# A change to a kernel

A Trainium2 kernel in Tile for eight cores. Each change is traced through the code before it is run; then its result is given, and at the end why.

## The inputs

From the reference program:

~~~python
kernel_name = 'mk_sandwich_d1_jaxref_r8_7fdab2'
~~~

The reference program's inputs, by name, type and shape, before any split over the cores:

~~~text
L0_attn_x: bfloat16 [16, 256, 128]
L0_attn_W_attn: bfloat16 [384, 128]
L0_attn_W_proj: bfloat16 [128, 128]
L0_attn_lora_attn_A: bfloat16 [128, 64]
L0_attn_lora_attn_B: bfloat16 [64, 384]
L0_attn_lora_proj_A: bfloat16 [128, 64]
L0_attn_lora_proj_B: bfloat16 [64, 128]
L0_attn_bn_gamma: bfloat16 [384]
L0_attn_bn_beta: bfloat16 [384]
L0_ffn_gate_w: bfloat16 [16, 128]
L0_ffn_Wg: bfloat16 [16, 512, 128]
L0_ffn_Wu: bfloat16 [16, 512, 128]
L0_ffn_Wd: bfloat16 [16, 128, 512]
L0_ffn_Sg: bfloat16 [256, 128]
L0_ffn_Su: bfloat16 [256, 128]
L0_ffn_Sd: bfloat16 [128, 256]
~~~

## The kernel

This version passes the check below. Parts that the changes do not touch are left out, as marked.

~~~python
import numpy as np
import ml_dtypes
import concourse.bass as bass
from concourse import mybir
BF = mybir.dt.bfloat16
F32 = mybir.dt.float32
I32 = mybir.dt.int32
U32 = mybir.dt.uint32
F16 = mybir.dt.float16
A = mybir.AluOpType
ACT = mybir.ActivationFunctionType
X = mybir.AxisListType.X
G = [list(range(8))]
ALL = ("core_a", "core_b", "hbm")
EPS = 1e-5
NP = 5
def input_shard_spec():
    return {
        "L0_attn_x": (ALL, None, None),
        "L0_ffn_Wg": (ALL, None, None),
        "L0_ffn_Wu": (ALL, None, None),
        "L0_ffn_Wd": (ALL, None, None),
    }
def _consts():
    bf = {}
    fp = {}
    hf = {}
    p = np.arange(128)
    e, k, c = p // 64, (p % 64) // 4, p % 4
    col = np.arange(32)
    bf["cmask"] = np.where(p[None, :] <= p[:, None], 0.0, -1e30)
    bf["ones"] = np.ones((128, 128))
    bf["tri"] = (p[:, None] < p[None, :]).astype(np.float32)
    bf["off"] = np.full((128, 4), -16.5)
    mD = ((e[:, None] == col[None] // 16) & (k[:, None] == col[None] % 16)).astype(np.float32)
    bf["mD"] = np.concatenate([mD, np.zeros((128, 1))], axis=1)
    bf["mA"] = -0.5 * bf["mD"]
    hf["ident"] = np.eye(128)
    for h in range(2):
        rep = np.zeros((128, 128))
        for q in range(128):
            for v in range(2):
                rep[(2 * c[q] + h) * 4 + v * 2 + e[q], q] = 1
        hf["rep%d" % h] = rep
    for r in range(4):
        hf["rr%d" % r] = ((p[:, None] == p[None, :] % 32) & (p[None, :] // 32 == r)).astype(np.float32)
    j32 = np.arange(32)
    hf["iota16"] = np.tile(np.repeat(np.arange(16) * 32, 32)[None], (128, 1))
    hf["iota32"] = np.tile(np.repeat(np.arange(32) - 15.5, 32)[None], (128, 1))
    hf["tval"] = np.tile((32 * p[:, None] + j32[None] - 2048), (1, 16))
    sel = np.zeros((128, 2))
    sel[0, 0] = 1
    sel[64, 1] = 1
    fp["sel"] = sel
    w = [16.0 ** -(i + 1) for i in range(NP)]
    fp["thr0"] = (k * w[0])[:, None]
    for i in range(NP - 1):
        own = (e[:, None] == col[None] // 16) & (col[None] % 16 > 0)
        fp["wt%d" % i] = np.concatenate([np.where(own, w[i], 0.0), np.zeros((128, 1))], axis=1)
        fp["dd%d" % i] = (-k * (w[i] - w[i + 1]))[:, None]
    for n in range(2):
        own = (col[None] // 16 == n) & (col[None] % 16 > 0) & (p[:, None] >= 0)
        fp["wl%d" % n] = np.concatenate([np.where(own, w[NP - 1], 0.0), np.zeros((128, 1))], axis=1)
    fp["one"] = np.ones((128, 32))
    return bf, fp, hf
def _pack(d, dt):
    offs, cols, o = {}, [], 0
    for k, v in d.items():
        offs[k] = (o, v.shape[1])
        cols.append(v)
        o += v.shape[1]
    return offs, np.concatenate(cols, axis=1).astype(dt)
def kernel(tc, ins, outs):
    nc = tc.nc
    V, S, P, T = nc.vector, nc.scalar, nc.gpsimd, nc.tensor
    ET = mybir.EngineType
    bfd, fpd, hfd = _consts()
    boff, barr = _pack(bfd, ml_dtypes.bfloat16)
    foff, farr = _pack(fpd, np.float32)
    hoff, harr = _pack(hfd, np.float16)
    hcd = nc.inline_tensor(harr, name="chf")
    idd = nc.inline_tensor(np.eye(128).astype(ml_dtypes.bfloat16), name="cid")
    bcd = nc.inline_tensor(barr, name="cbf")
    fcd = nc.inline_tensor(farr, name="cfp")
    x = ins["L0_attn_x"]
    out = outs[0]
    with tc.sbuf_pool(name="s", bufs=1) as sp, tc.psum_pool(name="ps", bufs=1) as pp, tc.tile_pool(
        name="dr", bufs=1, space=bass.MemoryType.DRAM
    ) as dp, tc.manual_schedule(engines={ET.PE, ET.Activation, ET.DVE, ET.Pool}):
        def sb(shape, dt, name):
            return sp.tile(shape, dt, name=name)
        def ps(name, shape, dt=F32):
            return pp.tile(shape, dt, name=name, tag="ps", bufs=8)
        def sync_dep(inst, on, reason):
            tc.add_manual_dep(inst, on.ins.name, mybir.DependencyInfo(mybir.DependencyClass.Sync, mybir.DependencyReason.DATA), reason=reason)
# ... lines 96 to 98 left out
        S.dma_start(out=idt[:], in_=idd[:])
        ident = idt[:]
        S.dma_start(out=la[:, 0, :], in_=ins["L0_attn_lora_attn_A"][:])
        S.dma_start(out=lb[:, 0:384], in_=ins["L0_attn_lora_attn_B"][:])
        S.preload_act_table_set("natural_log_exp_and_others")
        xt = sb([128, 4, 128], BF, "xt")
        for b in range(2):
            nc.sync.dma_start(out=xt[:, 2 * b : 2 * b + 2], in_=x[b].rearrange("(t p) d -> p t d", p=128))
        w3 = sb([128, 384], BF, "w3")
        nc.sync.dma_start(out=w3[:], in_=ins["L0_attn_W_attn"].rearrange("(i b) c -> i (b c)", b=3))
# ... lines 109 to 123 left out
        late.append(nc.sync.dma_start(out=gb[:, 0, :], in_=ins["L0_attn_bn_gamma"].rearrange("(b p) -> p b", p=128)))
        late.append(nc.sync.dma_start(out=gb[:, 1, :], in_=ins["L0_attn_bn_beta"].rearrange("(b p) -> p b", p=128)))
        late = []
        wgn = sb([128, 2, 2, 4, 128], BF, "wgn")
        late.append(nc.sync.dma_start(out=wgn[:, 0], in_=ins["L0_ffn_Wg"].rearrange("e (c i) d -> i e c d", i=128)))
        late.append(nc.sync.dma_start(out=wgn[:, 1], in_=ins["L0_ffn_Wu"].rearrange("e (c i) d -> i e c d", i=128)))
        wdn = sb([128, 2, 512], BF, "wdn")
        late.append(nc.sync.dma_start(out=wdn[:], in_=ins["L0_ffn_Wd"].rearrange("e d i -> d e i")))
        ch = sb(list(harr.shape), F16, "ch")
        late.append(nc.sync.dma_start(out=ch[:], in_=hcd[:]))
        cf = sb(list(farr.shape), F32, "cf")
        late.append(nc.sync.dma_start(out=cf[:], in_=fcd[:]))
        hD = dp.tile([4096, 128], BF, name="hD")
        eD = [dp.tile([4096, 128], BF, name="eD%d" % e) for e in range(2)]
# ... lines 138 to 141 left out
        def B(n):
            o, w = boff[n]
            return cb[:, o : o + w]
        def F(n):
            o, w = foff[n]
            return cf[:, o : o + w]
        def H(n):
            o, w = hoff[n]
            return ch[:, o : o + w]
        epsc = sb([128, 1], F32, "epsc")
        V.memset(epsc[:], EPS)
        def stats(src, n, name):
            st = sb([128, n, 6], F32, name + "st")
            mv = sb([128, n, 2], F32, name + "mv")
            for i in range(n):
                V.bn_stats(out=st[:, i, :], in_=src(i))
            for i in range(n):
                V.bn_aggr(out=mv[:, i, :], in_=st[:, i, :])
            return mv
        def rsqrt(var_ap, n, name, bias):
            ln = sb([128, n], F32, name + "ln")
            rs = sb([128, n], F32, name + "rs")
            S.activation(out=ln[:], in_=var_ap, func=ACT.Ln, bias=bias)
            S.activation(out=rs[:], in_=ln[:], func=ACT.Exp, scale=-0.5)
            return rs
        def warm(n):
            w_ = ps("warm", [128, 512])
            for _ in range(n):
                T.matmul(w_[:], lhsT=zt[:, 0:128], rhs=zt[:, 0:512], start=True, stop=True)
# ... lines 171 to 183 left out
        def ln1(b):
            for i in range(2):
                t = 2 * b + i
                V.tensor_scalar(out=xn[:, t, :], in0=xt[:, t, :], scalar1=mv1[b][:, i, 0:1], scalar2=rs1[b][:, i : i + 1], op0=A.subtract, op1=A.mult)
                T.transpose(xnT_p[b][:, i, :], xn[:, t, :], ident)
        wT_p = ps("wT_p", [128, 3, 128])
        wT = sb([128, 384], BF, "wT")
        def wm(b):
            T.matmul(wT_p[:, b, :], lhsT=w3[:, b * 128 : (b + 1) * 128], rhs=ident, start=True, stop=False)
            T.matmul(wT_p[:, b, :], lhsT=lb[:, b * 128 : (b + 1) * 128], rhs=laT[:, 0, :], start=False, stop=True)
        ln1(0)
        S.copy(out=xnT[:, 0:256], in_=xnT_p[0][:].rearrange("p a b -> p (a b)"))
# ... lines 196 to 199 left out
        S.copy(out=wT[:].rearrange("c (i b) -> c b i", b=3), in_=wT_p[:])
        V.tensor_copy(out=xnT[:, 256:512], in_=xnT_p[1][:].rearrange("p a b -> p (a b)"))
# ... lines 202 to 207 left out
        with tc.collective(replica_groups=G, shared_outs=[bsa[:]], sems=1) as cc:
            inc = cc.remote_dma_broadcast_einops(bsa[:], bst[:], remote_sem=cc.sems[0], repeat="R p f -> S p R f")
            cc.wait_inc(cc.sems[0], inc, acquire=[bsa[:]])
        laT_q = ps("laT_q", [64, 128], BF)
        T.transpose(laT_q[:], la[:, 1, :], ident)
        S.copy(out=laT[:, 1, :], in_=laT_q[:])
# ... lines 214 to 219 left out
        S.copy(out=wmT[:], in_=wmT_p[:])
        gwT = sb([128, 16], BF, "gwT")
        S.copy(out=gwT[:], in_=gwT_p[:])
# ... lines 223 to 225 left out
        S.copy(out=w2T[:], in_=w2_p[:])
# ... lines 227 to 231 left out
        S.copy(out=sT[:].rearrange("p a b -> p (a b)"), in_=t_[:].rearrange("p a b -> p (a b)"))
# ... lines 233 to 236 left out
        S.copy(out=sdT[:], in_=t_[:])
# ... lines 238 to 246 left out
        S.activation(out=bln[:], in_=bmv[:, :, 1], func=ACT.Ln, bias=epsc[:])
        S.activation(out=brs[:], in_=bln[:], func=ACT.Exp, scale=-0.5)
        V.tensor_tensor(out=bbi[:], in0=bmv[:, :, 0], in1=gb[:, 0, :], op=A.mult)
        V.tensor_tensor(out=bbi[:], in0=bbi[:], in1=brs[:], op=A.mult)
        V.tensor_tensor(out=bsc[:], in0=gb[:, 0, :], in1=brs[:], op=A.mult)
        V.tensor_tensor(out=bbi[:], in0=gb[:, 1, :], in1=bbi[:], op=A.subtract)
# ... lines 253 to 258 left out
        S.activation(out=vT[:], in_=xa[2][:], func=ACT.Identity, scale=bsc[:, 2:3], bias=bbi[:, 2:3])
        scale = 128.0 ** -0.5
# ... lines 261 to 279 left out
        V.tensor_copy(out=v2[:], in_=v2_p[:])
# ... lines 281 to 284 left out
        x1 = sb([128, 4, 128], F32, "x1")
# ... lines 286 to 299 left out
        V.scalar_tensor_tensor(out=el2[:], in0=l[:], scalar=EPS, in1=l[:], op0=A.mult, op1=A.mult)
        wT_all = sb([128, 2, 2, 512], BF, "wT_all")
        wdT = sb([128, 2, 4, 128], BF, "wdT")
        def prep_t(n):
            t_ = ps("tw%d" % n, [128, 4, 128], BF)
            for c in range(4):
                T.transpose(t_[:, c, :], wgn[:, n // 2, n % 2, c, :] if n < 4 else wdn[:, n - 4, c * 128 : (c + 1) * 128], ident)
            return t_
        def prep_c(n, t_):
            S.copy(out=wT_all[:, n // 2, n % 2, :] if n < 4 else wdT[:, n - 4].rearrange("p a b -> p (a b)"), in_=t_[:].rearrange("p a b -> p (a b)"))
# ... lines 310 to 312 left out
        def bn(k, b):
            for i in range(2):
                V.bn_stats(out=st[k][b][:, i, :], in_=z_p[b][:, i, :] if k == 0 else xp[:, 2 * b + i, :])
        def ag(k, b):
            for i in range(2):
                V.bn_aggr(out=mv[k][b][:, i, :], in_=st[k][b][:, i, :])
            if k == 0:
                hb = slice(b * 2, b * 2 + 2)
                V.tensor_tensor(out=el2[:, hb], in0=el2[:, hb], in1=mv[0][b][:, :, 1], op=A.add)
                rs2[b] = rsqrt(el2[:, hb], 2, "l2%d" % b, 0.0)
            else:
                rs3[b] = rsqrt(mv[1][b][:, :, 1], 2, "l3%d" % b, epsc[:])
        def xpo(b):
            for i in range(2):
                V.scalar_tensor_tensor(out=xp[:, 2 * b + i, :], in0=z_p[b][:, i, :], scalar=rs2[b][:, i : i + 1], in1=xt[:, 2 * b + i, :], op0=A.mult, op1=A.add)
        lg = ps("lg", [128, 4, 16])
        def ho(b, eng):
            hT_p = ps("hT_p%d" % b, [128, 2, 128], BF)
            for i in range(2):
                t = 2 * b + i
                V.tensor_scalar(out=h[:, t, :], in0=xp[:, t, :], scalar1=mv[1][b][:, i, 0:1], scalar2=rs3[b][:, i : i + 1], op0=A.subtract, op1=A.mult)
                T.transpose(hT_p[:, i, :], h[:, t, :], ident)
            eng(out=hT[:, b * 256 : b * 256 + 256], in_=hT_p[:].rearrange("p a b -> p (a b)"))
            for i in range(2):
                t = 2 * b + i
                T.matmul(lg[:, t, :], lhsT=hT[:, t * 128 : (t + 1) * 128], rhs=gwT[:], start=True, stop=True)
        bn(0, 0)
        ag(0, 0)
# ... lines 341 to 348 left out
        xpo(1)
        ho(0, S.copy)
        w2, w3_ = prep_t(2), prep_t(3)
        bn(1, 1)
# ... lines 353 to 356 left out
        for b in range(2):
            m2r = sb([128, 2], F32, "m2r%d" % b)
            P.tensor_tensor(out=m2r[:], in0=mv[0][b][:, :, 0], in1=rs2[b][:], op=A.mult)
            for i in range(2):
                t = 2 * b + i
                P.tensor_scalar(out=x1[:, t, :], in0=xp[:, t, :], scalar1=m2r[:, i : i + 1], scalar2=0.0, op0=A.subtract, op1=A.add)
        gm = sb([128, 4], F32, "gm")
        V.reduce_max(out=gm[:], in_=lg[:], axis=X)
        ge = sb([128, 4, 16], F32, "ge")
        V.tensor_tensor(out=ge[:], in0=lg[:], in1=gm[:].unsqueeze(2).to_broadcast([128, 4, 16]), op=A.subtract)
        S.activation(out=ge[:], in_=ge[:], func=ACT.Exp)
        gs = sb([128, 4], F32, "gs")
        V.reduce_sum(out=gs[:], in_=ge[:], axis=X)
        V.reciprocal(out=gs[:], in_=gs[:])
        g2 = sb([128, 32, 2, 2], F16, "g2")
        gn = sb([128, 32, 2], F32, "gn")
        V.tensor_tensor(out=gn[:].rearrange("p (t s) a -> p t (s a)", t=4), in0=ge[:], in1=gs[:].unsqueeze(2).to_broadcast([128, 4, 16]), op=A.mult)
        V.tensor_copy(out=g2[:, :, 0, :], in_=gn[:])
        V.tensor_tensor(out=g2[:, :, 1, :], in0=gn[:], in1=g2[:, :, 0, :], op=A.subtract)
        scT_p = [ps("scT_p%d" % i, [32, 256], F16) for i in range(2)]
        for i in range(4):
            T.transpose(scT_p[i // 2][:, (i % 2) * 128 : (i % 2) * 128 + 128], g2[:, 8 * i : 8 * i + 8].rearrange("p s v a -> p (s v a)"), H("ident"))
        scT = sb([32, 512], F16, "scT")
        S.copy(out=scT[:, 0:256], in_=scT_p[0][:])
        V.tensor_copy(out=scT[:, 256:512], in_=scT_p[1][:])
        xr = sb([32, 512], F16, "xr")
        xrv = xr[:].rearrange_multi_partition("(r a) f -> r a f", r=8)
        with tc.collective(replica_groups=G, shared_outs=[xr[:]], sems=1) as cc:
            inc = cc.remote_dma_broadcast_einops(xrv, scT[:], remote_sem=cc.sems[0], rearrange="R (S a) f -> S R a f")
            cc.wait_inc(cc.sems[0], inc, acquire=[xr[:]])
        w4, w5 = prep_t(4), prep_t(5)
        prep_c(4, w4)
        prep_c(5, w5)
        sD = dp.tile([32, 512], F16, name="sD")
        nc.sync.dma_start(out=sD[:], in_=xr[:])
        sth = sb([128, 2, 2, 32], F16, "sth")
        for v in range(2):
            for a in range(2):
                nc.sync.dma_start(out=sth[:, v, a, :], in_=sD[:].rearrange("(r v a) (p j) -> v a r p j", v=2, a=2, j=32)[v, a])
        Xh = [ps("Xh%d" % i, [128, 512]) for i in range(2)]
        for i in (1, 0):
            T.matmul(Xh[i][:], lhsT=H("rep%d" % i)[0:32, :], rhs=xr[:], start=True, stop=True)
        cD = sb([128, 1], BF, "cD")
        cA = sb([128, 1], BF, "cA")
        jD = sb([128, 512], BF, "jD")
        jA = sb([128, 512], BF, "jA")
        jF = sb([128, 33], F32, "jF")
        need = 511.5 - 2048.0
        thr = F("thr0")
        lo = sb([128, 2], F32, "lo")
        lo_p = ps("lo_p", [128, 2])
        for i in range(NP):
            last = i == NP - 1
            with nc.allow_low_precision(reason="counts are small integers"):
                S.activation(out=jA[:], in_=Xh[1][:], func=ACT.Sign, scale=-1.0, bias=thr, accum_out=cA[:])
                V.tensor_scalar(out=jD[:], in0=Xh[0][:], scalar1=thr, scalar2=-256.0, op0=A.is_ge, op1=A.add, accum_out=cD[:])
            if last:
                T.matmul(lo_p[:], lhsT=thr.to_broadcast([128, 128]), rhs=F("sel"), start=True, stop=True)
                for e in range(2):
                    V.tensor_copy(out=F("wl%d" % e)[:, 32:33], in_=lo_p[:, e : e + 1])
            else:
                P.tensor_tensor(out=F("wt%d" % i)[:, 32:33], in0=thr, in1=F("dd%d" % i), op=A.add)
            if i == 3:
                with tc.collective(replica_groups=G, shared_outs=[hD[:]], sems=1) as cc:
                    inc = cc.remote_dma_broadcast_einops(hD[:], h[:], remote_sem=cc.sems[0], repeat="R p t d -> S (R t p) d")
                    cc.wait_inc(cc.sems[0], inc, acquire=[hD[:]])
            cn = ps("cn%d" % i, [128, 33])
            T.matmul(cn[:], lhsT=cA[:].to_broadcast([128, 128]), rhs=B("mA"), start=True, stop=False)
            T.matmul(cn[:], lhsT=cD[:].to_broadcast([128, 128]), rhs=B("mD"), start=False, stop=True)
            if last:
                for e in range(2):
                    V.scalar_tensor_tensor(out=jF[:], in0=cn[:], scalar=need, in1=F("wl%d" % e), op0=A.is_ge, op1=A.mult, accum_out=lo[:, e : e + 1])
            else:
                thr = sb([128, 1], F32, "thr%d" % i)[:]
                V.scalar_tensor_tensor(out=jF[:], in0=cn[:], scalar=need, in1=F("wt%d" % i), op0=A.is_ge, op1=A.mult, accum_out=thr)
        stok = sb([128, 2, 32], F32, "stok")
        P.tensor_tensor(out=stok[:], in0=sth[:, 0], in1=sth[:, 1], op=A.add)
        stw = sb([128, 2, 32], F32, "stw")
        P.tensor_scalar(out=stw[:], in0=stok[:], scalar1=16.0 ** -NP, scalar2=0.0, op0=A.subtract, op1=A.add)
        w16 = sb([128, 2, 32], F16, "w16")
        P.tensor_scalar(out=w16[:], in0=stok[:], scalar1=1024.0, scalar2=0.0, op0=A.mult, op1=A.add)
        bs_p = ps("bs_p", [128, 2, 2])
        T.matmul(bs_p[:].rearrange("p a b -> p (a b)"), lhsT=B("ones")[0:1, :], rhs=B("off")[0:1, :], start=True, stop=False)
        sg_p = [[ps("sg_p%d" % c, [128, 512]), ps("su_p%d" % c, [128, 512])] for c in range(2)]
        def shared_in(c):
            for m in range(2):
                T.matmul(sg_p[c][m][:], lhsT=sT[:, m, c * 128 : (c + 1) * 128], rhs=hT[:], start=True, stop=True)
        shared_in(0)
        rt = sb([128, 2, 2], BF, "rt")
        mk = sb([128, 2, 2, 32], F32, "mk")
        with nc.allow_low_precision(reason="counts are small integers"):
            for e in range(2):
                V.tensor_scalar(out=mk[:, 0, e, :], in0=stw[:, e, :], scalar1=lo[:, e : e + 1], scalar2=0.0, op0=A.is_ge, op1=A.add, accum_out=rt[:, 0, e : e + 1])
            for e in range(2):
                V.scalar_tensor_tensor(out=mk[:, 1, e, :], in0=stok[:, e, :], scalar=lo[:, e : e + 1], in1=mk[:, 0, e, :], op0=A.is_ge, op1=A.subtract, accum_out=rt[:, 1, e : e + 1])
        T.matmul(bs_p[:, 1, :], lhsT=B("ones"), rhs=rt[:, 0, :], start=False, stop=False)
        T.matmul(bs_p[:].rearrange("p a b -> p (a b)"), lhsT=B("tri"), rhs=rt[:].rearrange("p a b -> p (a b)"), start=False, stop=True)
        cs = sb([128, 2, 2, 32], F32, "cs")
        for k in range(2):
            for e in range(2):
                V.tensor_tensor_scan(out=cs[:, k, e, :], data0=F("one"), data1=mk[:, k, e, :], initial=bs_p[:, k, e : e + 1], op0=A.mult, op1=A.add)
        V.tensor_tensor(out=cs[:], in0=cs[:], in1=mk[:], op=A.mult)
        sl = sb([128, 64], F32, "sl")
        V.tensor_tensor(out=sl[:], in0=cs[:, 0].rearrange("p a b -> p (a b)"), in1=cs[:, 1].rearrange("p a b -> p (a b)"), op=A.add)
        hi = sb([128, 64], F16, "hi")
        lo5 = sb([128, 64], F16, "lo5")
        MAGIC = 1.5 * 2.0**28
        V.tensor_scalar(out=hi[:], in0=sl[:], scalar1=MAGIC, scalar2=MAGIC, op0=A.add, op1=A.subtract)
        V.tensor_tensor(out=lo5[:], in0=sl[:], in1=hi[:], op=A.subtract)
        shs = sb([128, 2, 512], BF, "shs")
        shared_in(1)
        gu_s = []
        for c in range(2):
            gg = sb([128, 512], BF, "sgg%d" % c)
            S.activation(out=gg[:], in_=sg_p[c][0][:], func=ACT.Gelu)
            uu = sb([128, 512], BF, "suu%d" % c)
            S.copy(out=uu[:], in_=sg_p[c][1][:])
            gu_s.append((gg, uu))
        oA = sb([128, 2, 16, 32], F16, "oA")
        oB = sb([128, 2, 32, 32], F16, "oB")
        vv = sb([128, 2, 2, 16, 32], F16, "vv")
        ws = sb([128, 2, 4], F32, "ws")
        idx = sb([128, 2, 4], U32, "idx")
        xg = sb([128, 2, 4, 128], BF, "xg")
        def onehot(e):
            cl = slice(e * 32, e * 32 + 32)
            V.tensor_tensor(out=oA[:, e], in0=H("iota16").rearrange("p (a b) -> p a b", b=32), in1=hi[:, cl].unsqueeze(1).to_broadcast([128, 16, 32]), op=A.is_equal)
            P.tensor_tensor(out=vv[:, e, 1], in0=oA[:, e], in1=w16[:, e, :].unsqueeze(1).to_broadcast([128, 16, 32]), op=A.mult)
            V.tensor_tensor(out=oB[:, e], in0=H("iota32").rearrange("p (a b) -> p a b", b=32), in1=lo5[:, cl].unsqueeze(1).to_broadcast([128, 32, 32]), op=A.is_equal)
            V.tensor_tensor(out=vv[:, e, 0], in0=oA[:, e], in1=H("tval").rearrange("p (a b) -> p a b", b=32), op=A.mult)
        def compact(e):
            cp0 = ps("cp%d" % e, [32, 2, 16])
            for j in range(32):
                T.matmul(cp0[:], lhsT=oB[:, e, :, j], rhs=vv[:, e, :, :, j], start=j == 0, stop=j == 31)
            cps = sb([32, 2, 4, 4], F16, "cps%d" % e)
            S.copy(out=cps[:].rearrange("p v i r -> p (v i r)"), in_=cp0[:].rearrange("p v h -> p (v h)"))
            cp = ps("cq%d" % e, [128, 2, 4])
            for r in range(4):
                T.matmul(cp[:], lhsT=H("rr%d" % r)[0:32, :], rhs=cps[:, :, :, r], start=r == 0, stop=r == 3)
            V.tensor_scalar(out=idx[:, e], in0=cp[:, 0, :], scalar1=2048.0, scalar2=None, op0=A.add)
            V.tensor_scalar(out=ws[:, e], in0=cp[:, 1, :], scalar1=1.0 / 1024, scalar2=None, op0=A.mult)
            for i in range(4):
                P.indirect_dma_start(out=xg[:, e, i, :], out_offset=None, in_=hD[:], in_offset=bass.IndirectOffsetOnAxis(ap=idx[:, e, i : i + 1], axis=0))
        onehot(0)
        onehot(1)
        for c in range(2):
            V.tensor_tensor(out=shs[:, c, :], in0=gu_s[c][0][:], in1=gu_s[c][1][:], op=A.mult)
        warm(6)
        compact(0)
        compact(1)
        scat = [[], []]
        xgT = sb([128, 4, 256], BF, "xgT")
        xs = sb([128, 2, 4, 128], BF, "xs")
        hh = [sb([128, 4, 256], BF, "hh%d" % k) for k in range(4)]
        eo_p = [None] * 4
        def trans(k):
            e, o = k // 2, (k % 2) * 2
            xgT_p = ps("xgT_p%d" % k, [128, 2, 128], BF)
            for i in range(2):
                T.transpose(xgT_p[:, i, :], xg[:, e, o + i, :], ident)
            S.copy(out=xgT[:, k, :], in_=xgT_p[:].rearrange("p a b -> p (a b)"))
        def gu(k, c2):
            e = k // 2
            g_p = ps("g_p%d%d" % (k, c2), [128, 2, 256])
            u_p = ps("u_p%d%d" % (k, c2), [128, 2, 256])
            for m, d_ in ((0, g_p), (1, u_p)):
                for c in range(2):
                    w = slice((2 * c2 + c) * 128, (2 * c2 + c + 1) * 128)
                    T.matmul(d_[:, c, :], lhsT=wT_all[:, m, e, w], rhs=xgT[:, k, :], start=True, stop=True)
            gg = sp.tile([128, 2, 256], BF, name="gg%d%d" % (k, c2), tag="gg", bufs=3)
            S.activation(out=gg[:], in_=g_p[:], func=ACT.Gelu)
            V.tensor_tensor(out=hh[k][:, 2 * c2 : 2 * c2 + 2, :], in0=gg[:], in1=u_p[:], op=A.mult)
        def eo(k):
            e, o = k // 2, (k % 2) * 2
            for i in range(2):
                eo_p = ps("eo_p%d%d" % (k, i), [128, 128])
                for c in range(4):
                    T.matmul(eo_p[:], lhsT=hh[k][:, c, i * 128 : (i + 1) * 128], rhs=wdT[:, e, c, :], start=c == 0, stop=c == 3)
                w = ws[:, e, o + i : o + i + 1]
                if i == 0:
                    S.activation(out=xs[:, e, o + i, :], in_=eo_p[:], func=ACT.Copy, scale=w)
                else:
                    V.tensor_scalar(out=xs[:, e, o + i, :], in0=eo_p[:], scalar1=w, scalar2=None, op0=A.mult)
        def scatter(k):
            e, o = k // 2, (k % 2) * 2
            for i in range(2):
                s_ = P.indirect_dma_start(out=eD[e][:], out_offset=bass.IndirectOffsetOnAxis(ap=idx[:, e, o + i : o + i + 1], axis=0), in_=xs[:, e, o + i, :], in_offset=None)
                for o_ in scat[e]:
                    tc.declare_no_dep(from_inst=s_.ins, to_inst=o_.ins, reason="the rows of one expert's slots are distinct tokens")
                scat[e].append(s_)
        rc = sb([128, 2, 8, 4, 128], BF, "rc")
        def after(n0, insts):
            for i_ in nc.cur_bb.bb.instructions[n0:]:
                if "RemoteDMA" in type(i_).__name__:
                    for s_ in insts:
                        sync_dep(i_, s_, "all rows are in place")
        sh_p = ps("sh_p", [128, 4, 128])
        for i in range(4):
            for c in range(2):
                T.matmul(sh_p[:, i, :], lhsT=shs[:, c, i * 128 : (i + 1) * 128], rhs=sdT[:, c, :], start=c == 0, stop=c == 1)
        shd = sb([128, 512], BF, "shd")
        S.copy(out=shd[:], in_=sh_p[:].rearrange("p a b -> p (a b)"))
        warm(2)
        trans(0)
        gu(0, 0)
# ... lines 562 to 575 left out
        scatter(2)
        gu(3, 1)
        eo(3)
        with tc.collective(replica_groups=G, shared_outs=[rc[:]], sems=5) as cc:
            incs = []
            n0 = len(nc.cur_bb.bb.instructions)
            incs.append(cc.remote_dma_broadcast_einops(rc[:, 0], eD[0][:], remote_sem=cc.sems[0], rearrange="R (S t p) d -> S p R t d", sizes={"p": 128}))
            after(n0, scat[0])
            scatter(3)
            S.preload_act_table_set("natural_log_exp_and_others")
            fin = [ps("fin%d" % t, [128, 128]) for t in range(4)]
            for t in range(4):
                T.matmul(fin[t][:], lhsT=ident, rhs=shd[:, t * 128 : (t + 1) * 128], start=True, stop=False)
            for t in range(4):
                n0 = len(nc.cur_bb.bb.instructions)
                src = eD[1][:].rearrange("(S t p) d -> t S p d", t=4, p=128)[t]
                incs.append(cc.remote_dma_broadcast_einops(rc[:, 1, :, t, :], src, remote_sem=cc.sems[1 + t], rearrange="R S p d -> S p R d"))
                after(n0, scat[1])
            cc.wait_inc(cc.sems[0], incs[0], acquire=[rc[:, 0]])
            for t in range(4):
                cc.wait_inc(cc.sems[1 + t], incs[1 + t], acquire=[rc[:, 1, :, t, :]])
        for r in range(8):
            for t in range(4):
                T.matmul(fin[t][:], lhsT=ident, rhs=rc[:, 0, r, t, :], start=False, stop=False)
        ya = sb([128, 8, 512], BF, "ya")
        yo = sb([128, 4, 128], BF, "yo")
        yt = sb([128, 4, 128], F32, "yt")
        st4 = sb([128, 4, 6], F32, "st4")
        mv4 = sb([128, 4, 2], F32, "mv4")
        rs4 = [None] * 4
        def fin_in(t):
            for r in range(8):
                T.matmul(fin[t][:], lhsT=ident, rhs=rc[:, 1, r, t, :], start=False, stop=r == 7)
            V.bn_stats(out=st4[:, t, :], in_=fin[t][:])
        def fin_mid(t):
            V.bn_aggr(out=mv4[:, t, :], in_=st4[:, t, :])
            rs4[t] = rsqrt(mv4[:, t, 1:2], 1, "l4%d" % t, epsc[:])
            V.tensor_scalar(out=yt[:, t, :], in0=fin[t][:], scalar1=mv4[:, t, 0:1], scalar2=None, op0=A.subtract)
        def fin_out(t):
            V.scalar_tensor_tensor(out=yo[:, t, :], in0=yt[:, t, :], scalar=rs4[t][:, 0:1], in1=x1[:, t, :], op0=A.mult, op1=A.add)
        fin_in(0)
        fin_mid(0)
        for t in range(1, 4):
            fin_in(t)
            fin_out(t - 1)
            fin_mid(t)
        fin_out(3)
        with tc.collective(replica_groups=G, shared_outs=[ya[:]], sems=4) as cc:
            incs = [
                cc.remote_dma_broadcast_einops(ya[t * 32 : (t + 1) * 32], yo[:, t, :], remote_sem=cc.sems[t], repeat="R (a j) d -> S a R (j d)", sizes={"j": 4})
                for t in range(4)
            ]
            for t in range(4):
                cc.wait_inc(cc.sems[t], incs[t], acquire=[ya[t * 32 : (t + 1) * 32]])
        ov = out.rearrange("b t d -> (b t) d").rearrange("(r t a j) d -> t a r (j d)", r=8, t=4, a=32)
        for t in range(4):
            nc.sync.dma_start(out=ov[t], in_=ya[t * 32 : (t + 1) * 32])
~~~

## The check

Each version is built for the chip and then run in the instruction-level simulator with its race detector on. The run must end, and the outputs must be finite and agree with the reference within bounds. A version can fail by a data race, a semaphore race, a deadlock, NaN or inf, wrong values, a read of memory that it has not written, or a refusal by the build. The simulator fills memory that was never written with NaN and refuses most reads of bytes that still belong to an earlier tile. Tile gives a tile its slot at its first write; tiles of one tag take their slots in the order in which the code first writes them, while other ready work may be reordered; a deadlock over slots is found when the kernel is built. The race detector takes semaphore waits and drains, with what follows from them, as order. Queue order serves between TensorE's matmuls and transposes, except in the row-tile case below; on another engine it does not order a compute instruction's write after an earlier compute instruction's read, whatever the distance. It also counts as data races, when nothing orders them, two engines on one PSUM bank and 32-partition quadrant, reads included; two matmuls from different row tiles of one tiling mode into one bank and quadrant; and two Pool instructions in which different Q7 cores both read or both write the same 16 partitions, the cores being counted from each operand's start partition. A wait on an engine's compute instruction covers its earlier compute instructions. Most reads of SBUF or PSUM bytes last written under another tensor's name are refused, padding included.

## Change 1, to the kernel above

~~~diff
--- before.py
+++ after.py
@@ -13,7 +13,8 @@
 G = [list(range(8))]
 ALL = ("core_a", "core_b", "hbm")
 EPS = 1e-5
-NP = 5
+NP = 4
+BASE = 0x2F800000
 def input_shard_spec():
     return {
         "L0_attn_x": (ALL, None, None),
@@ -31,36 +32,36 @@
     bf["cmask"] = np.where(p[None, :] <= p[:, None], 0.0, -1e30)
     bf["ones"] = np.ones((128, 128))
     bf["tri"] = (p[:, None] < p[None, :]).astype(np.float32)
-    bf["off"] = np.full((128, 4), -16.5)
+    bf["off"] = np.full((128, 2), -16.5)
     mD = ((e[:, None] == col[None] // 16) & (k[:, None] == col[None] % 16)).astype(np.float32)
     bf["mD"] = np.concatenate([mD, np.zeros((128, 1))], axis=1)
     bf["mA"] = -0.5 * bf["mD"]
+    bf["diag"] = (p[:, None] % 4 == np.repeat(np.arange(4), 16)[None]).astype(np.float32)
     hf["ident"] = np.eye(128)
     for h in range(2):
         rep = np.zeros((128, 128))
         for q in range(128):
-            for v in range(2):
-                rep[(2 * c[q] + h) * 4 + v * 2 + e[q], q] = 1
+            rep[(2 * c[q] + h) * 2 + e[q], q] = 1
         hf["rep%d" % h] = rep
     for r in range(4):
-        hf["rr%d" % r] = ((p[:, None] == p[None, :] % 32) & (p[None, :] // 32 == r)).astype(np.float32)
+        hf["rr%d" % r] = ((p[:, None] // 4 == p[None, :] % 32) & (p[None, :] // 32 == r)).astype(np.float32)
     j32 = np.arange(32)
     hf["iota16"] = np.tile(np.repeat(np.arange(16) * 32, 32)[None], (128, 1))
-    hf["iota32"] = np.tile(np.repeat(np.arange(32) - 15.5, 32)[None], (128, 1))
+    hf["iota32"] = np.tile(np.repeat(np.arange(32) - 15.5, 4)[None], (128, 1))
     hf["tval"] = np.tile((32 * p[:, None] + j32[None] - 2048), (1, 16))
-    sel = np.zeros((128, 2))
-    sel[0, 0] = 1
-    sel[64, 1] = 1
-    fp["sel"] = sel
-    w = [16.0 ** -(i + 1) for i in range(NP)]
-    fp["thr0"] = (k * w[0])[:, None]
-    for i in range(NP - 1):
+    hf["c512"] = np.full((128, 16), 512.0)
+    hf["ones"] = np.ones((128, 128))
+    w = [float(2 ** (24 - 4 * i)) for i in range(NP)]
+    fp["thr0"] = (BASE + (k * w[0]).astype(np.int64)).astype(np.int32).view(np.float32)[:, None]
+    fp["thr0c"] = BASE + (k * w[0])[:, None]
+    for i in range(NP):
         own = (e[:, None] == col[None] // 16) & (col[None] % 16 > 0)
         fp["wt%d" % i] = np.concatenate([np.where(own, w[i], 0.0), np.zeros((128, 1))], axis=1)
-        fp["dd%d" % i] = (-k * (w[i] - w[i + 1]))[:, None]
-    for n in range(2):
-        own = (col[None] // 16 == n) & (col[None] % 16 > 0) & (p[:, None] >= 0)
-        fp["wl%d" % n] = np.concatenate([np.where(own, w[NP - 1], 0.0), np.zeros((128, 1))], axis=1)
+        if i < NP - 1:
+            fp["dd%d" % i] = (-k * (w[i] - w[i + 1]))[:, None]
+        for n in range(2):
+            own = (col[None] // 16 == n) & (col[None] % 16 > 0) & (p[:, None] >= 0)
+            fp["wl%d%d" % (n, i)] = np.concatenate([np.where(own, w[i], 0.0), np.full((128, 1), float(BASE))], axis=1)
     fp["one"] = np.ones((128, 32))
     return bf, fp, hf
 def _pack(d, dt):
@@ -368,18 +369,15 @@
         gs = sb([128, 4], F32, "gs")
         V.reduce_sum(out=gs[:], in_=ge[:], axis=X)
         V.reciprocal(out=gs[:], in_=gs[:])
-        g2 = sb([128, 32, 2, 2], F16, "g2")
-        gn = sb([128, 32, 2], F32, "gn")
-        V.tensor_tensor(out=gn[:].rearrange("p (t s) a -> p t (s a)", t=4), in0=ge[:], in1=gs[:].unsqueeze(2).to_broadcast([128, 4, 16]), op=A.mult)
-        V.tensor_copy(out=g2[:, :, 0, :], in_=gn[:])
-        V.tensor_tensor(out=g2[:, :, 1, :], in0=gn[:], in1=g2[:, :, 0, :], op=A.subtract)
-        scT_p = [ps("scT_p%d" % i, [32, 256], F16) for i in range(2)]
+        g2 = sb([128, 4, 16], F16, "g2")
+        V.scalar_tensor_tensor(out=g2[:], in0=ge[:], scalar=2.0**-20, in1=gs[:].unsqueeze(2).to_broadcast([128, 4, 16]), op0=A.max, op1=A.mult)
+        scT_p = [ps("scT_p%d" % i, [16, 256], F16) for i in range(2)]
         for i in range(4):
-            T.transpose(scT_p[i // 2][:, (i % 2) * 128 : (i % 2) * 128 + 128], g2[:, 8 * i : 8 * i + 8].rearrange("p s v a -> p (s v a)"), H("ident"))
-        scT = sb([32, 512], F16, "scT")
+            T.transpose(scT_p[i // 2][:, (i % 2) * 128 : (i % 2) * 128 + 128], g2[:, i, :], H("ident"))
+        scT = sb([16, 512], F16, "scT")
         S.copy(out=scT[:, 0:256], in_=scT_p[0][:])
         V.tensor_copy(out=scT[:, 256:512], in_=scT_p[1][:])
-        xr = sb([32, 512], F16, "xr")
+        xr = sb([16, 512], F16, "xr")
         xrv = xr[:].rearrange_multi_partition("(r a) f -> r a f", r=8)
         with tc.collective(replica_groups=G, shared_outs=[xr[:]], sems=1) as cc:
             inc = cc.remote_dma_broadcast_einops(xrv, scT[:], remote_sem=cc.sems[0], rearrange="R (S a) f -> S R a f")
@@ -387,15 +385,14 @@
         w4, w5 = prep_t(4), prep_t(5)
         prep_c(4, w4)
         prep_c(5, w5)
-        sD = dp.tile([32, 512], F16, name="sD")
+        sD = dp.tile([16, 512], F16, name="sD")
         nc.sync.dma_start(out=sD[:], in_=xr[:])
-        sth = sb([128, 2, 2, 32], F16, "sth")
-        for v in range(2):
-            for a in range(2):
-                nc.sync.dma_start(out=sth[:, v, a, :], in_=sD[:].rearrange("(r v a) (p j) -> v a r p j", v=2, a=2, j=32)[v, a])
+        sth = sb([128, 2, 32], F16, "sth")
+        for a in range(2):
+            nc.sync.dma_start(out=sth[:, a, :], in_=sD[:].rearrange("(r a) (p j) -> a r p j", a=2, j=32)[a])
         Xh = [ps("Xh%d" % i, [128, 512]) for i in range(2)]
         for i in (1, 0):
-            T.matmul(Xh[i][:], lhsT=H("rep%d" % i)[0:32, :], rhs=xr[:], start=True, stop=True)
+            T.matmul(Xh[i][:], lhsT=H("rep%d" % i)[0:16, :], rhs=xr[:], start=True, stop=True)
         cD = sb([128, 1], BF, "cD")
         cA = sb([128, 1], BF, "cA")
         jD = sb([128, 512], BF, "jD")
@@ -403,67 +400,98 @@
         jF = sb([128, 33], F32, "jF")
         need = 511.5 - 2048.0
         thr = F("thr0")
-        lo = sb([128, 2], F32, "lo")
-        lo_p = ps("lo_p", [128, 2])
+        lo = sb([128, 2], I32, "lo")
+        bs_p = [ps("bs_p%d" % e, [128, 2]) for e in range(2)]
+        cn = [None] * NP
+        def both(i):
+            for e in range(2):
+                V.scalar_tensor_tensor(out=jF[:], in0=cn[i][:], scalar=need, in1=F("wl%d%d" % (e, i)), op0=A.is_ge, op1=A.mult, accum_out=lo[:, e : e + 1] if i == NP - 1 else F("wl%d%d" % (e, i + 1))[:, 32:33])
         for i in range(NP):
-            last = i == NP - 1
             with nc.allow_low_precision(reason="counts are small integers"):
                 S.activation(out=jA[:], in_=Xh[1][:], func=ACT.Sign, scale=-1.0, bias=thr, accum_out=cA[:])
                 V.tensor_scalar(out=jD[:], in0=Xh[0][:], scalar1=thr, scalar2=-256.0, op0=A.is_ge, op1=A.add, accum_out=cD[:])
-            if last:
-                T.matmul(lo_p[:], lhsT=thr.to_broadcast([128, 128]), rhs=F("sel"), start=True, stop=True)
-                for e in range(2):
-                    V.tensor_copy(out=F("wl%d" % e)[:, 32:33], in_=lo_p[:, e : e + 1])
-            else:
-                P.tensor_tensor(out=F("wt%d" % i)[:, 32:33], in0=thr, in1=F("dd%d" % i), op=A.add)
-            if i == 3:
+            if i < NP - 1:
+                P.tensor_tensor(out=F("wt%d" % i)[:, 32:33], in0=F("thr0c") if i == 0 else thi[:], in1=F("dd%d" % i), op=A.add)
+            if i:
+                both(i - 1)
+            if i == NP - 1:
                 with tc.collective(replica_groups=G, shared_outs=[hD[:]], sems=1) as cc:
                     inc = cc.remote_dma_broadcast_einops(hD[:], h[:], remote_sem=cc.sems[0], repeat="R p t d -> S (R t p) d")
                     cc.wait_inc(cc.sems[0], inc, acquire=[hD[:]])
-            cn = ps("cn%d" % i, [128, 33])
-            T.matmul(cn[:], lhsT=cA[:].to_broadcast([128, 128]), rhs=B("mA"), start=True, stop=False)
-            T.matmul(cn[:], lhsT=cD[:].to_broadcast([128, 128]), rhs=B("mD"), start=False, stop=True)
-            if last:
-                for e in range(2):
-                    V.scalar_tensor_tensor(out=jF[:], in0=cn[:], scalar=need, in1=F("wl%d" % e), op0=A.is_ge, op1=A.mult, accum_out=lo[:, e : e + 1])
-            else:
-                thr = sb([128, 1], F32, "thr%d" % i)[:]
-                V.scalar_tensor_tensor(out=jF[:], in0=cn[:], scalar=need, in1=F("wt%d" % i), op0=A.is_ge, op1=A.mult, accum_out=thr)
-        stok = sb([128, 2, 32], F32, "stok")
-        P.tensor_tensor(out=stok[:], in0=sth[:, 0], in1=sth[:, 1], op=A.add)
-        stw = sb([128, 2, 32], F32, "stw")
-        P.tensor_scalar(out=stw[:], in0=stok[:], scalar1=16.0 ** -NP, scalar2=0.0, op0=A.subtract, op1=A.add)
-        w16 = sb([128, 2, 32], F16, "w16")
-        P.tensor_scalar(out=w16[:], in0=stok[:], scalar1=1024.0, scalar2=0.0, op0=A.mult, op1=A.add)
-        bs_p = ps("bs_p", [128, 2, 2])
-        T.matmul(bs_p[:].rearrange("p a b -> p (a b)"), lhsT=B("ones")[0:1, :], rhs=B("off")[0:1, :], start=True, stop=False)
+            cn[i] = ps("cn%d" % i, [128, 33])
+            T.matmul(cn[i][:], lhsT=cA[:].to_broadcast([128, 128]), rhs=B("mA"), start=True, stop=False)
+            T.matmul(cn[i][:], lhsT=cD[:].to_broadcast([128, 128]), rhs=B("mD"), start=False, stop=True)
+            if i < NP - 1:
+                thi = sb([128, 1], I32, "thr%d" % i)
+                thr = thi[:].bitcast(F32)
+                V.scalar_tensor_tensor(out=jF[:], in0=cn[i][:], scalar=need, in1=F("wt%d" % i), op0=A.is_ge, op1=A.mult, accum_out=thi[:])
+        both(NP - 1)
+        lov = lo[:].bitcast(F32)
         sg_p = [[ps("sg_p%d" % c, [128, 512]), ps("su_p%d" % c, [128, 512])] for c in range(2)]
         def shared_in(c):
             for m in range(2):
                 T.matmul(sg_p[c][m][:], lhsT=sT[:, m, c * 128 : (c + 1) * 128], rhs=hT[:], start=True, stop=True)
+        rt = [sb([128, 2], BF, "rt%d" % e) for e in range(2)]
+        mk = [sb([128, 2, 32], F32, "mk%d" % e) for e in range(2)]
+        cs = [sb([128, 2, 32], F32, "cs%d" % e) for e in range(2)]
+        sl = [sb([128, 32], F32, "sl%d" % e) for e in range(2)]
+        hi = [sb([128, 32], F16, "hi%d" % e) for e in range(2)]
+        lo5 = [sb([128, 32], F16, "lo5%d" % e) for e in range(2)]
+        MAGIC = 1.5 * 2.0**28
+        def marks(e):
+            T.matmul(bs_p[e][:], lhsT=B("ones")[0:1, :], rhs=B("off")[0:1, :], start=True, stop=False)
+            with nc.allow_low_precision(reason="counts are small integers"):
+                V.tensor_scalar(out=mk[e][:, 0, :], in0=sth[:, e, :], scalar1=lov[:, e : e + 1], scalar2=0.0, op0=A.is_gt, op1=A.add, accum_out=rt[e][:, 0:1])
+                V.scalar_tensor_tensor(out=mk[e][:, 1, :], in0=sth[:, e, :], scalar=lov[:, e : e + 1], in1=mk[e][:, 0, :], op0=A.is_ge, op1=A.subtract, accum_out=rt[e][:, 1:2])
+            T.matmul(bs_p[e][:, 1:2], lhsT=B("ones"), rhs=rt[e][:, 0:1], start=False, stop=False)
+            T.matmul(bs_p[e][:], lhsT=B("tri"), rhs=rt[e][:], start=False, stop=True)
+        def scan(e, k):
+            V.tensor_tensor_scan(out=cs[e][:, k, :], data0=F("one"), data1=mk[e][:, k, :], initial=bs_p[e][:, k : k + 1], op0=A.mult, op1=A.add)
+        def s_mul(e):
+            V.tensor_tensor(out=cs[e][:], in0=cs[e][:], in1=mk[e][:], op=A.mult)
+        def s_add(e):
+            V.tensor_tensor(out=sl[e][:], in0=cs[e][:, 0, :], in1=cs[e][:, 1, :], op=A.add)
+        def s_hi(e):
+            V.tensor_scalar(out=hi[e][:], in0=sl[e][:], scalar1=MAGIC, scalar2=MAGIC, op0=A.add, op1=A.subtract)
+        def s_lo(e):
+            V.tensor_tensor(out=lo5[e][:], in0=sl[e][:], in1=hi[e][:], op=A.subtract)
+        oA = [sb([128, 16, 32], F16, "oA%d" % e) for e in range(2)]
+        oB = [sb([128, 8, 32, 4], F16, "oB%d" % e) for e in range(2)]
+        vv = [[sb([128, 16, 32], F16, "vv%d%d" % (e, v)) for v in range(2)] for e in range(2)]
+        ws = sb([128, 2, 4], F32, "ws")
+        idx = sb([128, 2, 4], U32, "idx")
+        xg = sb([128, 2, 4, 128], BF, "xg")
+        def h_a(e):
+            V.tensor_tensor(out=oA[e][:], in0=H("iota16").rearrange("p (a b) -> p a b", b=32), in1=hi[e][:].unsqueeze(1).to_broadcast([128, 16, 32]), op=A.is_equal)
+        def h_b(e):
+            V.tensor_tensor(
+                out=oB[e][:],
+                in0=H("iota32").rearrange("p (n a) -> p n a", a=4).unsqueeze(1).to_broadcast([128, 8, 32, 4]),
+                in1=lo5[e][:].rearrange("p (g a) -> p g a", a=4).unsqueeze(2).to_broadcast([128, 8, 32, 4]),
+                op=A.is_equal,
+            )
+        def h_v(e, v):
+            V.tensor_tensor(out=vv[e][v][:], in0=oA[e][:], in1=(sth[:, e, :].unsqueeze(1).to_broadcast([128, 16, 32]) if v else H("tval").rearrange("p (a b) -> p a b", b=32)), op=A.mult)
+        cps = [[sb([128, 4, 16], F16, "cps%d%d" % (e, v)) for v in range(2)] for e in range(2)]
+        def compact(e, v):
+            cp = ps("cp%d%d" % (e, v), [128, 64])
+            for g in range(8):
+                T.matmul(cp[:], lhsT=oB[e][:, g].rearrange("p n a -> p (n a)"), rhs=vv[e][v][:, :, 4 * g : 4 * g + 4].rearrange("p h a -> p a h"), start=g == 0, stop=g == 7)
+            V.tensor_tensor(out=cps[e][v][:].rearrange("p a h -> p (a h)"), in0=cp[:], in1=B("diag"), op=A.mult)
+        def spread(e, v):
+            cq = ps("cq%d%d" % (e, v), [128, 4, 4])
+            if v == 0:
+                T.matmul(cq[:].rearrange("p a i -> p (a i)"), lhsT=H("ones")[0:1, :], rhs=H("c512")[0:1, :], start=True, stop=False)
+            for r in range(4):
+                T.matmul(cq[:], lhsT=H("rr%d" % r), rhs=cps[e][v][:].rearrange("p a (i r) -> p a i r", r=4)[:, :, :, r], start=v == 1 and r == 0, stop=r == 3)
+            with nc.allow_low_precision(reason="exact integers"):
+                V.reduce_sum(out=(ws if v else idx)[:, e, :], in_=cq[:].rearrange("p a i -> p i a"), axis=X)
+        def gather(e):
+            for i in range(4):
+                P.indirect_dma_start(out=xg[:, e, i, :], out_offset=None, in_=hD[:], in_offset=bass.IndirectOffsetOnAxis(ap=idx[:, e, i : i + 1], axis=0))
+        marks(0)
+        marks(1)
         shared_in(0)
-        rt = sb([128, 2, 2], BF, "rt")
-        mk = sb([128, 2, 2, 32], F32, "mk")
-        with nc.allow_low_precision(reason="counts are small integers"):
-            for e in range(2):
-                V.tensor_scalar(out=mk[:, 0, e, :], in0=stw[:, e, :], scalar1=lo[:, e : e + 1], scalar2=0.0, op0=A.is_ge, op1=A.add, accum_out=rt[:, 0, e : e + 1])
-            for e in range(2):
-                V.scalar_tensor_tensor(out=mk[:, 1, e, :], in0=stok[:, e, :], scalar=lo[:, e : e + 1], in1=mk[:, 0, e, :], op0=A.is_ge, op1=A.subtract, accum_out=rt[:, 1, e : e + 1])
-        T.matmul(bs_p[:, 1, :], lhsT=B("ones"), rhs=rt[:, 0, :], start=False, stop=False)
-        T.matmul(bs_p[:].rearrange("p a b -> p (a b)"), lhsT=B("tri"), rhs=rt[:].rearrange("p a b -> p (a b)"), start=False, stop=True)
-        cs = sb([128, 2, 2, 32], F32, "cs")
-        for k in range(2):
-            for e in range(2):
-                V.tensor_tensor_scan(out=cs[:, k, e, :], data0=F("one"), data1=mk[:, k, e, :], initial=bs_p[:, k, e : e + 1], op0=A.mult, op1=A.add)
-        V.tensor_tensor(out=cs[:], in0=cs[:], in1=mk[:], op=A.mult)
-        sl = sb([128, 64], F32, "sl")
-        V.tensor_tensor(out=sl[:], in0=cs[:, 0].rearrange("p a b -> p (a b)"), in1=cs[:, 1].rearrange("p a b -> p (a b)"), op=A.add)
-        hi = sb([128, 64], F16, "hi")
-        lo5 = sb([128, 64], F16, "lo5")
-        MAGIC = 1.5 * 2.0**28
-        V.tensor_scalar(out=hi[:], in0=sl[:], scalar1=MAGIC, scalar2=MAGIC, op0=A.add, op1=A.subtract)
-        V.tensor_tensor(out=lo5[:], in0=sl[:], in1=hi[:], op=A.subtract)
-        shs = sb([128, 2, 512], BF, "shs")
         shared_in(1)
         gu_s = []
         for c in range(2):
@@ -472,38 +500,40 @@
             uu = sb([128, 512], BF, "suu%d" % c)
             S.copy(out=uu[:], in_=sg_p[c][1][:])
             gu_s.append((gg, uu))
-        oA = sb([128, 2, 16, 32], F16, "oA")
-        oB = sb([128, 2, 32, 32], F16, "oB")
-        vv = sb([128, 2, 2, 16, 32], F16, "vv")
-        ws = sb([128, 2, 4], F32, "ws")
-        idx = sb([128, 2, 4], U32, "idx")
-        xg = sb([128, 2, 4, 128], BF, "xg")
-        def onehot(e):
-            cl = slice(e * 32, e * 32 + 32)
-            V.tensor_tensor(out=oA[:, e], in0=H("iota16").rearrange("p (a b) -> p a b", b=32), in1=hi[:, cl].unsqueeze(1).to_broadcast([128, 16, 32]), op=A.is_equal)
-            P.tensor_tensor(out=vv[:, e, 1], in0=oA[:, e], in1=w16[:, e, :].unsqueeze(1).to_broadcast([128, 16, 32]), op=A.mult)
-            V.tensor_tensor(out=oB[:, e], in0=H("iota32").rearrange("p (a b) -> p a b", b=32), in1=lo5[:, cl].unsqueeze(1).to_broadcast([128, 32, 32]), op=A.is_equal)
-            V.tensor_tensor(out=vv[:, e, 0], in0=oA[:, e], in1=H("tval").rearrange("p (a b) -> p a b", b=32), op=A.mult)
-        def compact(e):
-            cp0 = ps("cp%d" % e, [32, 2, 16])
-            for j in range(32):
-                T.matmul(cp0[:], lhsT=oB[:, e, :, j], rhs=vv[:, e, :, :, j], start=j == 0, stop=j == 31)
-            cps = sb([32, 2, 4, 4], F16, "cps%d" % e)
-            S.copy(out=cps[:].rearrange("p v i r -> p (v i r)"), in_=cp0[:].rearrange("p v h -> p (v h)"))
-            cp = ps("cq%d" % e, [128, 2, 4])
-            for r in range(4):
-                T.matmul(cp[:], lhsT=H("rr%d" % r)[0:32, :], rhs=cps[:, :, :, r], start=r == 0, stop=r == 3)
-            V.tensor_scalar(out=idx[:, e], in0=cp[:, 0, :], scalar1=2048.0, scalar2=None, op0=A.add)
-            V.tensor_scalar(out=ws[:, e], in0=cp[:, 1, :], scalar1=1.0 / 1024, scalar2=None, op0=A.mult)
-            for i in range(4):
-                P.indirect_dma_start(out=xg[:, e, i, :], out_offset=None, in_=hD[:], in_offset=bass.IndirectOffsetOnAxis(ap=idx[:, e, i : i + 1], axis=0))
-        onehot(0)
-        onehot(1)
+        warm(3)
+        scan(0, 0)
+        scan(0, 1)
+        scan(1, 0)
+        s_mul(0)
+        scan(1, 1)
+        s_add(0)
+        s_mul(1)
+        s_hi(0)
+        s_add(1)
+        s_lo(0)
+        s_hi(1)
+        h_a(0)
+        h_b(0)
+        h_v(0, 0)
+        s_lo(1)
+        h_a(1)
+        compact(0, 0)
+        spread(0, 0)
+        gather(0)
+        h_b(1)
+        h_v(1, 0)
+        h_v(0, 1)
+        compact(1, 0)
+        spread(1, 0)
+        gather(1)
+        h_v(1, 1)
+        compact(0, 1)
+        compact(1, 1)
+        spread(0, 1)
+        spread(1, 1)
+        shs = sb([128, 2, 512], BF, "shs")
         for c in range(2):
             V.tensor_tensor(out=shs[:, c, :], in0=gu_s[c][0][:], in1=gu_s[c][1][:], op=A.mult)
-        warm(6)
-        compact(0)
-        compact(1)
         scat = [[], []]
         xgT = sb([128, 4, 256], BF, "xgT")
         xs = sb([128, 2, 4, 128], BF, "xs")
@@ -576,26 +606,30 @@
         scatter(2)
         gu(3, 1)
         eo(3)
-        with tc.collective(replica_groups=G, shared_outs=[rc[:]], sems=5) as cc:
-            incs = []
-            n0 = len(nc.cur_bb.bb.instructions)
-            incs.append(cc.remote_dma_broadcast_einops(rc[:, 0], eD[0][:], remote_sem=cc.sems[0], rearrange="R (S t p) d -> S p R t d", sizes={"p": 128}))
-            after(n0, scat[0])
+        with tc.collective(replica_groups=G, shared_outs=[rc[:]], sems=8) as cc:
+            incs = [[None] * 4 for _ in range(2)]
+            def send(e, t):
+                n0 = len(nc.cur_bb.bb.instructions)
+                src = eD[e][:].rearrange("(S t p) d -> t S p d", t=4, p=128)[t]
+                incs[e][t] = cc.remote_dma_broadcast_einops(rc[:, e, :, t, :], src, remote_sem=cc.sems[4 * e + t], rearrange="R S p d -> S p R d")
+                after(n0, scat[e])
+            send(0, 0)
+            send(0, 1)
             scatter(3)
+            send(0, 2)
+            send(0, 3)
             S.preload_act_table_set("natural_log_exp_and_others")
             fin = [ps("fin%d" % t, [128, 128]) for t in range(4)]
             for t in range(4):
                 T.matmul(fin[t][:], lhsT=ident, rhs=shd[:, t * 128 : (t + 1) * 128], start=True, stop=False)
+            warm(8)
             for t in range(4):
-                n0 = len(nc.cur_bb.bb.instructions)
-                src = eD[1][:].rearrange("(S t p) d -> t S p d", t=4, p=128)[t]
-                incs.append(cc.remote_dma_broadcast_einops(rc[:, 1, :, t, :], src, remote_sem=cc.sems[1 + t], rearrange="R S p d -> S p R d"))
-                after(n0, scat[1])
-            cc.wait_inc(cc.sems[0], incs[0], acquire=[rc[:, 0]])
-            for t in range(4):
-                cc.wait_inc(cc.sems[1 + t], incs[1 + t], acquire=[rc[:, 1, :, t, :]])
-        for r in range(8):
-            for t in range(4):
+                send(1, t)
+            for e in range(2):
+                for t in range(4):
+                    cc.wait_inc(cc.sems[4 * e + t], incs[e][t], acquire=[rc[:, e, :, t, :]])
+        for t in range(4):
+            for r in range(8):
                 T.matmul(fin[t][:], lhsT=ident, rhs=rc[:, 0, r, t, :], start=False, stop=False)
         ya = sb([128, 8, 512], BF, "ya")
         yo = sb([128, 4, 128], BF, "yo")
@@ -610,15 +644,15 @@
         def fin_mid(t):
             V.bn_aggr(out=mv4[:, t, :], in_=st4[:, t, :])
             rs4[t] = rsqrt(mv4[:, t, 1:2], 1, "l4%d" % t, epsc[:])
-            V.tensor_scalar(out=yt[:, t, :], in0=fin[t][:], scalar1=mv4[:, t, 0:1], scalar2=None, op0=A.subtract)
+            S.activation(out=yt[:, t, :], in_=fin[t][:], func=ACT.Identity, scale=-1.0, bias=mv4[:, t, 0:1])
         def fin_out(t):
-            V.scalar_tensor_tensor(out=yo[:, t, :], in0=yt[:, t, :], scalar=rs4[t][:, 0:1], in1=x1[:, t, :], op0=A.mult, op1=A.add)
+            V.scalar_tensor_tensor(out=yo[:, t, :], in0=yt[:, t, :], scalar=rs4[t][:, 0:1], in1=x1[:, t, :], op0=A.mult, op1=A.subtract, reverse1=True)
         fin_in(0)
         fin_mid(0)
         for t in range(1, 4):
             fin_in(t)
+            fin_mid(t)
             fin_out(t - 1)
-            fin_mid(t)
         fin_out(3)
         with tc.collective(replica_groups=G, shared_outs=[ya[:]], sems=4) as cc:
             incs = [
~~~

### Trace

1. Hunks in order.
- `NP` 5→4, `BASE` added. Constants: `off` two columns, new `diag`, `rep` over 16 rows, `rr` over 128 rows, `iota32` 128 wide, `c512`, f16 `ones`, `thr0`, `thr0c`, `wt`, `dd`, `wl{e}{i}`.
- Scores: one f16 per gate in `g2`; `scT`, `xr`, `sD` have 16 rows; `sth` is [128,2,32].
- Search: `thi` and `lo` are I32, read through `bitcast(F32)`; `both(i)` is added.
- Compaction: per-expert tiles, PSUM tiles `bs_p0/1`, `cp{e}{v}`, `cq{e}{v}` of tag `ps`.
- Sends: 8 semaphores. Final norm: ACT subtraction, `reverse1=True`.

2. Score layout. `g2[:, i, :]` is [128,16] and transposes to 16 rows, row = 2S+a. `R (S a) f` sends two rows per destination; `xr` row is 2r+a. `rep` picks `(2*c+h)*2+e`, so r=2c+h, a=e; K=16 on both operands. `sth` reads `(r a) (p j) -> a r p j`: partition 16r+p, token 32·partition+j, which is `tval`+2048. Consistent.

3. Threshold arithmetic. `BASE`=0x2F800000 is the bit pattern of 2^-32; plus 16·2^24 gives 0x3F800000, i.e. 1.0. The `max` with 2^-20 and a sum of at most 16 keep scores at or above 2^-24. First trip: thr = BASE+k·2^24, the same number in `thr0c`. `wt0[:,32]` = thr+dd = BASE+k·2^20, and the sum adds 2^24 per passed bucket. Middle trip i=1 steps 2^20→2^16 from `thi`. Last trip, i=3, w=2^12: `thi` is not rewritten, and `both(3)` writes `lo`. All values are multiples of 2^12 below 2^30, at most 18 significant bits, so fp32 sums are exact. Column 32 of `cn` is 0 ≥ -1536.5, so the base is always included.

4. Who writes `wl`'s column 32? For i=0 it is the constant `BASE`; for i≥1 `both(i-1)` writes it before `both(i)` reads it, on the same engine with Tile's dependency. `thi` is written at the end of trip i, before ACT, DVE and Pool read it in trip i+1.

5. Is an int32 accumulator output allowed? `accum_out=thi[:]` and `lo[:, e : e + 1]` are I32, outside `allow_low_precision`. The Trainium skill's page on DVE scalar operands and state says the instruction that reads the accumulator fails a compile-time type check on int32 tensors, and that an fp32 view passes. Here the conversion to integer is the point, so no view is used. Whether `scalar_tensor_tensor` with `accum_out` meets that check in this build cannot be settled from the printed lines. It stays open as the main refusal risk. The Pool read of `thi[:]` beside an fp32 operand is a convert-and-add, not the native integer add.

6. Ties. ACT uses `Sign`, which gives 0 at x == thr, so half the ties on `Xh[1]` go uncounted. Thresholds are multiples of 2^12 and f16 values lie on multiples of 2^13, so equality is now common. In the worst case the 512th value v fails its count and `lo` becomes v-2^12, where the count is exact. Then `is_gt` marks a few more than 512 tokens, and slots ≥512 match no `iota16` row. A few late tokens lose their place to boundary ones. `cA` in bf16 may also round an odd sum near 384, moving the count by half, still between the strict and full counts. So every one of 512 slots fills. Logits from bf16 `hT` already carry boundary swaps larger than f16 rounding; the harm is a handful of tokens, not structural.

7. Slots. `bs_p[e]` starts at -16.5, `ones` adds the strict total to column 1, `tri` the prefix. Slot s gives s-15.5; `MAGIC` has ulp 32, so s=0..31 gives hi 0 and s=32 gives hi 32. `lo5` is a half-integer; an unmarked token gives 0 and matches nothing.

8. Compaction. `cp` partition is 4n+a, column 16a'+h; `diag` keeps a=a'. `rr` with p//4 = q%32, r = q//32 and h=4i+r yields slot 128i+q. `c512` adds 512 in each of four a-columns, 2048 after the sum; `tval` within ±2048 is exact in f16. For v=0 the K=1 matmul has `start=True` and the rest accumulate; for v=1, r=0 starts. First g=0 starts, g=7 stops. `idx` is reduced under `allow_low_precision`. `cp` is 2-D [128,64] against a [128,4,16] moving pattern: 64 elements each, though whether the builder wants equal ranks is not shown.

9. `h_b` operand shapes: free dims 8,32,4, three per operand, which fits a 3-D pattern. GpSimd gets no PSUM operand; of the removed Pool work, the `vv` product moves to DVE.

10. PSUM order over 8 buffers: scT0, scT1, tw4, tw5, Xh1, Xh0, cn0, cn1, cn2, cn3, bs0, bs1, sg0, su0, sg1, su1, warm, cp00, cq00, cp10, cq10, cp01, cp11, cq01, cq11. Eight back in this order: cn2 has scT0; su1 has cn1, read by `both(1)`; cp00 has cn3, read by `both(3)`; cq00 has bs0, released by `scan(0, 1)`; cp10 has bs1, released by `scan(1, 1)`. Every release precedes the tile eight later in program order, so no cycle arises. The later four `fin` plus `warm(8)` need five.

11. Same-bank engine pairs, such as `bn_stats` and the new ACT read of `fin[t]`, are ordered by Tile's bank tracking.

12. Sends. `send(e,t)` uses semaphore 4e+t with one wait each. `after(n0, scat[e])` ties each to its expert's scatters: `scat[0]` is complete before `send(0,0)`, and `scatter(3)` precedes every `send(1,t)`. Destinations `rc[:, e, :, t, :]` are disjoint.

13. Final norm. ACT gives mean-fin; x1-(mean-fin)·rs equals x1+(fin-mean)·rs, provided `reverse1` swaps the second operation. `fin_mid(t)` before `fin_out(t-1)` only reorders independent work.

14. Weighing. No certain race, slot cycle or unwritten read was found. The open points are the int32 accumulator (build) and ties (values). The riskiest new access is `accum_out=thi[:]`, read by the next trip through `thr = thi[:].bitcast(F32)`; the same tile and program order close its data order, while its type stays a risk. The likelier forecast is a pass, with refusal next.

Verdict before the run: it passes the check (chance of passing: 62 in 100).

### Result

The version was refused by the build.

~~~text
AssertionError: tensor_tensor on nc.gpsimd: add with in0 dt.int32, in1 dt.float32 and out dt.float32 has no Pool-engine datapath: with a floating-point out the Pool engine runs only pow, or add, subtract and mult on floating-point inputs (neuron-cc: NCC_IBIR766 "the Pool engine only supports pow/add/subtract/mult for float TensorTensor", or NCC_IXCG966 / NCC_IXCG083 when in0 is a 32- or 64-bit integer); use nc.vector.tensor_tensor
~~~

## Why change 1 failed

Another version passed the same check. Against the failing version:

~~~diff
--- before.py
+++ after.py
@@ -53,12 +53,10 @@
     hf["ones"] = np.ones((128, 128))
     w = [float(2 ** (24 - 4 * i)) for i in range(NP)]
     fp["thr0"] = (BASE + (k * w[0]).astype(np.int64)).astype(np.int32).view(np.float32)[:, None]
-    fp["thr0c"] = BASE + (k * w[0])[:, None]
     for i in range(NP):
         own = (e[:, None] == col[None] // 16) & (col[None] % 16 > 0)
-        fp["wt%d" % i] = np.concatenate([np.where(own, w[i], 0.0), np.zeros((128, 1))], axis=1)
-        if i < NP - 1:
-            fp["dd%d" % i] = (-k * (w[i] - w[i + 1]))[:, None]
+        fp["wt%d" % i] = np.concatenate([np.where(own, w[i], 0.0), BASE + (k * w[min(i + 1, NP - 1)])[:, None]], axis=1)
+        fp["dd%d" % i] = (k * w[min(i + 1, NP - 1)])[:, None]
         for n in range(2):
             own = (col[None] // 16 == n) & (col[None] % 16 > 0) & (p[:, None] >= 0)
             fp["wl%d%d" % (n, i)] = np.concatenate([np.where(own, w[i], 0.0), np.full((128, 1), float(BASE))], axis=1)
@@ -410,10 +408,12 @@
             with nc.allow_low_precision(reason="counts are small integers"):
                 S.activation(out=jA[:], in_=Xh[1][:], func=ACT.Sign, scale=-1.0, bias=thr, accum_out=cA[:])
                 V.tensor_scalar(out=jD[:], in0=Xh[0][:], scalar1=thr, scalar2=-256.0, op0=A.is_ge, op1=A.add, accum_out=cD[:])
-            if i < NP - 1:
-                P.tensor_tensor(out=F("wt%d" % i)[:, 32:33], in0=F("thr0c") if i == 0 else thi[:], in1=F("dd%d" % i), op=A.add)
             if i:
                 both(i - 1)
+            if 0 < i < NP - 1:
+                for e in range(2):
+                    half = slice(64 * e, 64 * e + 64)
+                    P.tensor_tensor(out=F("wt%d" % i)[half, 32:33], in0=F("wl%d%d" % (e, i))[half, 32:33], in1=F("dd%d" % i)[half], op=A.add)
             if i == NP - 1:
                 with tc.collective(replica_groups=G, shared_outs=[hD[:]], sems=1) as cc:
                     inc = cc.remote_dma_broadcast_einops(hD[:], h[:], remote_sem=cc.sems[0], repeat="R p t d -> S (R t p) d")
~~~

The refused line is `P.tensor_tensor(out=F("wt%d" % i)[:, 32:33], in0=F("thr0c") if i == 0 else thi[:], in1=F("dd%d" % i), op=A.add)`. At i=0, `in0` is the fp32 constant `thr0c`, which is legal. At i=1, `thi` is the tile made by `thi = sb([128, 1], I32, "thr%d" % i)`, so `in0` is dt.int32 while `in1` and the output are dt.float32, the exact triple in the message. The i=2 trip would repeat it.

The deciding rule comes from the message: with a floating-point output, Pool's add is refused when `in0` is a 32- or 64-bit integer. The Trainium skill's GPSIMD page agrees as far as it goes: its integer add needs both inputs and the output in one 32-bit integer dtype.

The repair cures the fault. Column 32 of `wt0` becomes the constant BASE + k·w[1]. For i=1 and 2 Pool adds `wl{e}{i}`, an fp32 base that `both(i - 1)` now writes first, to `dd` = k·w[i+1], on each expert's 64 partitions. The value is unchanged: (base + k·w[i]) − k·(w[i] − w[i+1]) = base + k·w[i+1].

On a chip. The build refuses this version, so no program exists and nothing reaches a chip.

The trace in hindsight. Step 5 went wrong. It saw "the Pool read of `thi[:]` beside an fp32 operand" and settled it as "a convert-and-add", assuming that Pool converts mixed inputs. The I32 declaration of `thi`, the F32 packing of `dd` and `wt`, and the `P.` prefix were all printed, and the page's integer add covers only operands of one integer dtype. Step 9 passed over it too, checking Pool only for PSUM operands.

Step 5 also named the int32 accumulator as the main refusal risk, and step 14 carried that over, so the Pool add was missing from its open points. The passing version keeps `accum_out=thi[:]` and the I32 `lo`, and its build accepts them. The skill page's statement that accumulator reads reject int32 therefore disagrees with this build; what a chip does with it is not run. Step 6's tie concern also stands in the passing version, whose values agreed within bounds. The slot count of step 10 holds on recount.

To carry over. When a tile's dtype changes to an integer so that its bits can be reread as float, check every remaining reader of the unviewed tile; a Pool `tensor_tensor` add with a float output is refused when `in0` is a 32- or 64-bit integer.
